# A change to a kernel

A Trainium2 kernel in raw Bass. Each change is traced through the code before it is run; then its result is given, and at the end why.

## The inputs

From the reference program:

~~~python
kernel_name = 'mk_metaformer_d2_conv_nhwc768_r4_fcccb0'
~~~

The reference program's inputs, by name, type and shape:

~~~text
x: float32 [8, 16, 16, 192]
L0_conv_qkv_w: float32 [576, 192]
L0_conv_qkv_b: float32 [576]
L0_conv_proj_w: float32 [192, 192]
L0_conv_proj_b: float32 [192]
L0_conv_rel_pos_h: float32 [27, 16]
L0_conv_rel_pos_w: float32 [27, 16]
L0_ffn_Wg: float32 [192, 8]
L0_ffn_bg: float32 [8]
L0_ffn_W1: float32 [8, 192, 768]
L0_ffn_b1: float32 [8, 768]
L0_ffn_W2: float32 [8, 768, 192]
L0_ffn_b2: float32 [8, 192]
L1_conv_qkv_w: float32 [144, 48]
L1_conv_proj_w: float32 [192, 192]
L1_conv_proj_b: float32 [192]
L1_ffn_gate_w: float32 [8, 192]
L1_ffn_w1: float32 [8, 192, 768]
L1_ffn_b1: float32 [8, 768]
L1_ffn_w2: float32 [8, 768, 192]
L1_ffn_b2: float32 [8, 192]
~~~

## The kernel

This version passes the check below. Parts that the changes do not touch are left out, as marked.

~~~python
from contextlib import ExitStack
import concourse.bass as bass
from concourse import mybir
F32 = mybir.dt.float32
F32R = mybir.dt.float32r
BF16 = mybir.dt.bfloat16
F16 = mybir.dt.float16
I32 = mybir.dt.int32
ALU = mybir.AluOpType
ACT = mybir.ActivationFunctionType
AX = mybir.AxisListType
P = 128
IMGS, SIDE, C = 8, 16, 192
PIX = SIDE * SIDE
T = IMGS * PIX
TILES = T // P
KC = 96
BLKS = 4
BT = T // BLKS
TPB = BT // P
NEG = -float(2 ** 30)
WS, NH, HD = 14, 12, 16
WA = WS * WS
WAH = WA // 2
# ... lines 25 to 27 left out
NB = 2 * NB1
PADS = 240
HG = 6
# ... lines 31 to 42 left out
DIL = (1, 2, 3)
GRP, GCH = 4, C // 4
SPU = 8
E, F, FT = 8, 768, 768 // P
SLOTS = 42
MT = (2 * T - E) // P + E
KA, KB = P, C - P
W1C, W2C = 2 * F, FT * C
LN_EPS = (1e-6, 1e-5, 1e-6, 1e-5)
def build(nc, a, out):
    ctx = ExitStack()
    with ctx:
        def sb(name, shape, dt=F32):
            return ctx.enter_context(nc.sbuf_tensor(name, shape, dt))
        def sem(name):
            return ctx.enter_context(nc.semaphore(name))
        def dram(name, shape):
            return nc.dram_tensor(name, shape, F32, kind="Internal").ap()
        qd = dram("qd", [BLKS, QDROWS, NH, BT])
# ... lines 62 to 68 stand in the diff
        xnT_v = xnT[0:KC, :].rearrange("p (k t) -> p k t", k=2)
        xn = sb("xn", [P, 2, TPB, C])
# ... lines 71 to 77 stand in the diff
        bg = [sb(f"bg{l}", [P, E]) for l in range(2)]
        b1s = [sb(f"b1s{l}", [P, E * FT]) for l in range(2)]
        bqk0 = sb("bqk0", [P, 3])
        stats = sb("stats", [P, BLKS, TPB, 6])
# ... lines 82 to 87 left out
        qq = sb("qq", [P, 6144], F32R)
        kk = sb("kk", [P, 6144], F32R)
        pk = sb("pk", [P, NH, PADS], F32R)
# ... lines 91 to 97 left out
        rt = sb("rt", [P, 2816])
# ... lines 99 to 101 left out
        ROUTE_STEPS = [0]
        ps = ctx.enter_context(nc.psum_tensor("ps", [P, 8, 512], F32))
        at = 0
        CST, CST_AT = {}, {}
# ... lines 106 to 109 left out
        ident = CST["ident"]
        trib, iotb, onesb, iotsb = (CST[n].bitcast(BF16) for n in ("tri", "iot", "ones", "slots"))
        maskb = CST["mask"].bitcast(BF16).rearrange("p (h n) -> p h n", h=2)
        def ar(word, shape, parts=P):
            n = 1
            for s in shape:
                n *= s
            v = arena[0:parts, word:word + n]
            names = "abcd"[:len(shape)]
            if len(shape) > 1:
                v = v.rearrange(f"p ({' '.join(names)}) -> p {' '.join(names)}",
                                **{k: s for k, s in zip(names, shape)})
            return v
        def xt_(word, shape, parts=P):
            n = 1
            for s in shape:
                n *= s
            v = xnT[0:parts, word:word + n]
            names = "abcd"[:len(shape)]
            if len(shape) > 1:
                v = v.rearrange(f"p ({' '.join(names)}) -> p {' '.join(names)}",
                                **{k: s for k, s in zip(names, shape)})
            return v
# ... lines 133 to 170 left out
        def s_(name):
            if name not in S:
                S[name] = sem(name)
            return S[name]
# ... lines 175 to 179 left out
        first, rest = range(1), range(1, BLKS)
# ... lines 181 to 269 left out
        def nx_copy(act, l, b):
# ... lines 271 to 276 left out
            for half in range(2):
                cols = slice(half * BT // 2, (half + 1) * BT // 2)
                nc.scalar.activation(xnTb[b % 2][:, :, cols], ps[0:KC, u:u + 2, cols], ACT.Copy)\
                    .then_inc(s_("nx_copied"), 1)
        def router_logits(pe, l, b, lo=0, hi=TPB):
# ... lines 282 to 290 left out
        def window_pieces(s):
            rest = s[:, 2 * WA:BT].rearrange("p (i n) -> p i n", i=2)
            return (s[:, 0:2 * WA].rearrange("p (i y x) -> p i y x", i=2, x=WS),
                    rest[:, :, 0:NBD].rearrange("p i (y x) -> p i y x", x=SIDE - WS),
                    rest[:, :, NBD:NB1].rearrange("p i (y x) -> p i y x", x=WS))
        def natural_pieces(s):
            v = s.rearrange("p (i y x) -> p i y x", i=2, y=SIDE)
            return v[:, :, 0:WS, 0:WS], v[:, :, :, WS:SIDE], v[:, :, WS:SIDE, 0:WS]
        ST, SM, PV, MISC = 0, 2, 5, 6
# ... lines 300 to 307 left out
        def misc_uses():
# ... lines 309 to 313 left out
            for b in range(BLKS):
                def at(s, slot):
# ... lines 316 to 338 left out
        FULL, EMPTIED, BEFORE, BANK = {}, {}, {}, {}
# ... lines 340 to 345 left out
        for kind, b, start, end in sorted(misc_uses(), key=lambda use: use[2]):
            if start < len(FRONT):
                bank = start % 8
            else:
                bank = min((MISC, MISC + 1), key=lambda k: busy[k][0])
# ... lines 351 to 359 left out
        def stores(kind):
            lo, hi = slice(0, H0), slice(H0, NH)
# ... lines 362 to 382 left out
        def attn0_sync(sp):
            def load(b, cc):
                G = b * CPB + cc
                if b:
                    sp.wait_ge(s_("st_done"), (G - CPB + 1) * HC * UNITS)
                else:
                    sp.wait_ge(s_("k_rows"), cc + 1)
                sp.wait_ge(s_(f"kept_a{b}"), 8 * 16)
                if cc >= 2:
                    sp.wait_ge(s_(f"kept_b{b}"), 8 * 16)
                hs = slice(cc * HC, (cc + 1) * HC)
                for r, lo, hi in ((0, 0, 32), (R_DUP, 0, HD), (R_REL2, 32, QLO), (R_LO, QLO, QDROWS)):
                    sp.dma_start(q0[r:r + hi - lo, cc].bitcast(F32), qd[b, lo:hi, hs]).then_inc(s_(f"chunk_in{cc}"), 16)
                for r, lo in ((R_HI, 0), (R_DUP, HD), (R_LO, 0)):
                    sp.dma_start(k0[r:r + HD, cc].bitcast(F32), kd[b, lo:lo + HD, hs]).then_inc(s_(f"chunk_in{cc}"), 16)
# ... lines 398 to 420 left out
        def attn0_pool(pool):
# ... lines 422 to 425 left out
            def heads_split(kind, b):
                m = int(kind[1])
                pool.wait_ge(s_(EMPTIED[kind, b][0]), EMPTIED[kind, b][1])
                if m < 2:
                    rows = P if m == 0 else P // 2
# ... lines 431 to 471 left out
        def attn0_vector(v):
# ... lines 473 to 486 left out
            def values(b, g):
                v.wait_ge(s_("misc_full"), FULL[f"v{g}", b])
                bank, hs = BANK[f"v{g}", b], slice(g * HG, (g + 1) * HG)
                bias = bv0[:].rearrange("p (h c) -> p h c", c=HD)[:, hs]
                nc.vector.tensor_tensor(v0[b % 2][0:WAH, 0:4, hs, 0:HD],
                                        ps[0:WAH, bank, 0:4 * KC].rearrange("p (k h c) -> p k h c", k=4, c=HD),
                                        bias[0:WAH].unsqueeze(1).broadcast_to([WAH, 4, HG, HD]), ALU.add)
                nc.vector.tensor_tensor(v0[b % 2][0:NB, 4, hs, 0:HD],
                                        ps[0:NB, bank, 4 * KC:5 * KC].rearrange("p (h c) -> p h c", c=HD),
                                        bias[0:NB], ALU.add).then_inc(s_("dve_emptied"), 1)
# ... lines 497 to 546 left out
            for b in range(BLKS):
                for s in range(STEPS):
                    H = b * NH + s
# ... lines 550 to 562 left out
        def attn0_tensor(pe):
# ... lines 564 to 599 left out
            def values(b, g):
                bank_free(pe, f"v{g}", b)
                for k in range(5):
                    rows = NB if k == 4 else WAH
                    for kc in range(2):
                        last = mm(ps[0:rows, BANK[f"v{g}", b], k * KC:(k + 1) * KC],
                                  xnTb[b % 2][:, kc, k * WAH:k * WAH + rows],
                                  wv0[:, kc, g * KC:(g + 1) * KC], start=kc == 0, stop=kc == 1)
                last.then_inc(s_("misc_full"), 1)
# ... lines 609 to 625 left out
            def scores(H, u):
                b, cc, j = H // NH, H // HC % CPB, H % HC
                if j == 0 and u == 0:
                    pe.wait_ge(s_(f"nm_in{cc}"), (b + 1) * 16)
                n = H * UNITS + u
                bank = ST + n % 2
                if n >= 2:
                    pe.wait_ge(s_("exp_done"), n - 1)
                q, k, p_ = q0[0:R_MAX + 1, cc, j], k0[0:R_MAX + 1, cc, j], pk[0:R_MAX + 1, cc * HC + j]
                if u < 2:
                    for c in range(2):
                        at = u * WA + c * WAH
                        last = mm(ps[0:WAH, bank, c * WA:(c + 1) * WA], k[:, at:at + WAH], q[:, u * WA:(u + 1) * WA],
                                  start=True, stop=True)
                else:
                    rhs = q[:, 2 * WA:BT]
                    mm(ps[0:NB, bank, 0:NB], k[:, 2 * WA:BT], rhs, start=True, stop=True)
                    for c in range(2):
                        last = mm(ps[0:NB, bank, (c + 1) * NB:(c + 2) * NB], p_[:, c * NB:(c + 1) * NB], rhs,
                                  start=True, stop=True)
                last.then_inc(s_("st_done"), 1)
# ... lines 647 to 795 left out
            for b in range(BLKS):
                for s in range(STEPS):
                    H = b * NH + s
# ... lines 799 to 817 left out
        def attn0_scalar(act):
            def exponentials(H, u):
                n = H * UNITS + u
                act.wait_ge(s_("st_done"), n + 1)
                if H >= EXPS and u == 0:
                    act.wait_ge(s_("pv_done"), (H - EXPS) // HP + 1)
                if u < 2:
                    e = nc.scalar.activation(pa[H % EXPS][0:WAH, u], ps[0:WAH, ST + n % 2, 0:2 * WA], ACT.Exp)
                else:
                    e = nc.scalar.activation(pb[H % EXPS][0:NB],
                                             ps[0:NB, ST + n % 2, 0:3 * NB].rearrange("p (c n) -> p c n", c=3), ACT.Exp)
                e.then_inc(s_("exp_done"), 1)
# ... lines 830 to 833 left out
            def round_heads(b, m):
# ... lines 835 to 837 left out
                bank = BANK[f"t{m}", b]
# ... lines 839 to 841 left out
            def copy_relative(b, m):
                rows = H0 * WS if m < 2 else P - HD // 2
# ... lines 844 to 910 left out
            for b in range(BLKS):
                for s in range(STEPS):
                    H = b * NH + s
# ... lines 914 to 926 left out
        RANKS, TOTALS, TABLES, PIECE = 5, 6, 7, 8
        DOWN, XT = 6, 7
        TRIPS = MT // 3
        COLS = 2 * TILES
# ... lines 931 to 962 left out
        def moe_vector(v, l):
            vec = nc.vector
            at = [0]
# ... lines 966 to 976 left out
            logits, masked, shifted, place, ex = (tmp(TILES, E) for _ in range(5))
# ... lines 978 to 982 left out
            pos, row, tile_, place_, slab = (tmp(COLS) for _ in range(5))
# ... lines 984 to 986 left out
            count = [l * ROUTE_STEPS[0]]
# ... lines 988 to 1001 left out
            for k, (src, value) in enumerate(((logits, top), (masked, second))):
# ... lines 1003 to 1007 left out
                if k == 0:
                    vec.tensor_tensor(shifted, logits, per_token(top), ALU.subtract).then_inc(s_("shifted"), 1)
# ... lines 1010 to 1012 left out
            vec.tensor_copy(totb[:], ps[:, TOTALS, 0:2].unsqueeze(2).broadcast_to([P, 2, P])).then_inc(s_("totals_out"), 1)
# ... lines 1014 to 1017 left out
            step(vec.tensor_tensor(below, CST["lt"].rearrange("p (a b) -> p a b", a=E),
                                   tiles.unsqueeze(1).broadcast_to([P, E, E]), ALU.mult))
# ... lines 1020 to 1031 left out
            def rows_hot(i):
                cs = slice(i * PIECE, (i + 1) * PIECE)
                return vec.tensor_tensor(rowhot[:, cs], iotb.unsqueeze(1).broadcast_to([P, PIECE, P]),
                                         place_[:, cs].unsqueeze(2).broadcast_to([P, PIECE, P]), ALU.is_equal)
            vec.tensor_tensor(ids, iotsb.unsqueeze(1).broadcast_to([P, COLS, SLOTS]),
                              slab.unsqueeze(2).broadcast_to([P, COLS, SLOTS]), ALU.is_equal).then_inc(s_("tilehot"), 1)
# ... lines 1038 to 1049 left out
            vec.tensor_scalar(gidx[:], table, -1.0, 0.0, ALU.add, ALU.max).then_inc(s_("routed"), 1)
# ... lines 1051 to 1068 left out
            n0 = l * MT
# ... lines 1070 to 1073 left out
            def result(n, trip, r):
                e = v.value_load(te[0:1, bass.ds(n - n0, 1)], min_val=0, max_val=E - 1)
                v.wait_ge(s_("down_done"), n + 1 + 2)
                v.wait_ge(s_(f"scattered{r}"), (trip + l * TRIPS) * 16)
                vec.tensor_tensor(ys[r], ps[:, DOWN, 0:C], b2s[:, e, :], ALU.add).then_inc(s_("y_ready"), 1)
# ... lines 1079 to 1093 left out
            v.wait_ge(s_("te_ready"), l + 1)
            for r in range(2):
                expert_weights(n0 + r, 0, r, False)
# ... lines 1097 to 1102 stand in the diff
                    if k:
                        v.wait_ge(s_("first_added"), l * BLKS + b + 1)
                    for t in range(b * TPB, (b + 1) * TPB):
                        last = vec.scalar_tensor_tensor(x_sb[:, t], yt[:, t, k], gw[:, k, t:t + 1], x_sb[:, t],
                                                        ALU.mult, ALU.add)
                    last.then_inc(s_("combined" if k else "first_added"), 1)
                if l == 0 and b % 2:
                    v.wait_ge(s_("combined"), b + 1)
                    ln_attn1(v, b // 2)
        def moe_tensor(pe, l):
            n0 = l * MT
            mm = nc.tensor.matmul
# ... lines 1115 to 1130 left out
            for h in range(2):
                last = mm(ps[:, RANKS, 0:COLS * E + E], totb[:, h], maskb[:, h], start=False, stop=h == 1,
                          skip_group_check=True)
# ... lines 1134 to 1147 left out
            def down(n, r):
                e = pe.value_load(te[0:1, bass.ds(n - n0, 1)], min_val=0, max_val=E - 1)
                pe.wait_ge(s_("hid_ready"), n + 1)
                pe.wait_ge(s_("y_ready"), n)
                for f in range(FT):
                    last = mm(ps[:, DOWN, 0:C], hidT[r][:, f, :], w2s[:, e, f, :], start=f == 0, stop=f == FT - 1)
                last.then_inc(s_("down_done"), 1)
            def body(trip, r, first, last_):
# ... lines 1156 to 1158 left out
                for f in range(FT):
                    mm(hidden(r, f), wcura[r][:, f * P:(f + 1) * P], xgT[:, 0, :], start=f < 2, stop=False,
                       skip_group_check=True)
                for f in range(FT):
                    rows = slice(f % 2 * KB, (f % 2 + 1) * KB)
# ... lines 1164 to 1174 left out
            down(n0 + MT - 1, 2)
        def moe_scalar(act, l):
            for b in (BLKS - 1,) if l == 0 else range(BLKS):
                nx_copy(act, l, b)
# ... lines 1179 to 1184 stand in the diff
                e = act.value_load(te[0:1, bass.ds(n - l * MT, 1)], min_val=0, max_val=E - 1)
                act.wait_ge(s_("up_done"), n + 1)
                act.wait_ge(s_("down_done"), n)
# ... lines 1188 to 1195 left out
        def moe_pool(pool, l):
# ... lines 1197 to 1200 left out
            def gather(n, r):
                nc.gpsimd.tensor_copy(gcur[:, r:r + 1], gidx[:, bass.ds(n - n0, 1)]).then_inc(s_("gcur_ready"), 1)
# ... lines 1203 to 1207 left out
            def scatter(n, r):
                pool.wait_ge(s_("y_ready"), n + 1)
                held(2, n)
                nc.gpsimd.tensor_copy(scur[:, r:r + 1], sidx[:, bass.ds(n - n0, 1)]).then_inc(s_("scur_ready"), 1)
# ... lines 1212 to 1216 left out
            n0 = l * MT
            for b in range(BLKS):
# ... lines 1219 to 1223 left out
                rows = xnd[l][b * BT:(b + 1) * BT].rearrange("(t p) c -> p t c", p=P)
                for cols, src in ((slice(0, C), slice(0, C)), (slice(C, 2 * P), slice(KA, C))):
                    pool.dma_start(rows[:, :, cols], normed(1, b)[:, :, src]).then_inc(s_(f"xn_kept{b % 2}"), 16)
# ... lines 1227 to 1231 left out
            def body(trip, r, first, last):
# ... lines 1233 to 1236 left out
                    gather(n + 3, r)
                if not first:
                    scatter(n - 1, (r - 1) % 3)
# ... lines 1240 to 1311 stand in the diff
            sp.wait_ge(s_("y1_out"), 16 * 12)
            flat = y1d.rearrange("s n c -> (s n c)").rearrange("(t p c) -> p t c", p=P, c=C)
            for b in range(BLKS):
# ... lines 1315 to 1418 stand in the diff
                u = b % 2 * 2
                nc.vector.tensor_tensor(xs, xs, ps[:, u:u + 2, 0:2 * C].rearrange("p h (t c) -> p h t c", t=2), ALU.add)\
                    .then_inc(s_("proj1_out"), 1)
                if b % 2:
# ... lines 1423 to 1459 stand in the diff
                    pe.wait_ge(s_("yT_ready"), b - 1)
                for k in range(2):
                    for j in range(TPB):
                        last = nc.tensor.transpose(ps[0:KC, 4 + b % 2 * 2 + k, j * P:(j + 1) * P],
                                                   yl[:, b * TPB + j, k * KC:(k + 1) * KC], ident)
# ... lines 1465 to 1477 stand in the diff
                if b < BLKS:
                    transpose(b)
                if b:
                    project(b - 1)
# ... lines 1482 to 1514 stand in the diff
                sp.dma_start(x_sb[:, b * TPB:(b + 1) * TPB, :],
                             a["x"].rearrange("(t p) c -> p t c", p=P)[:, b * TPB:(b + 1) * TPB, :])\
# ... lines 1517 to 1527 left out
            sp.dma_start(cpt[0:R_MAX + 1], a["cpad"][0:R_MAX + 1]).then_inc(s_("pad_in"), 16)
            sp.dma_start(kq[0:R_MAX + 1], a["kb0"]).then_inc(s_("pad_in"), 16)
# ... lines 1530 to 1536 stand in the diff
            moe_sync(sp, 0)
            attn1_sync(sp)
            moe_sync(sp, 1)
            for b in range(BLKS):
                sp.wait_ge(s_("combined"), BLKS + b + 1)
                sp.dma_start(out[b * BT:(b + 1) * BT].rearrange("(t p) c -> p t c", p=P),
                             x_sb[:, b * TPB:(b + 1) * TPB]).then_inc(s_("out"), 16)
            sp.wait_ge(s_("out"), 16 * BLKS)
        @block.vector
        def _(v):
# ... lines 1547 to 1549 left out
            nc.vector.tensor_scalar(keys, keys, HD ** -0.5, None, ALU.mult).then_inc(s_("wqk_ready"), 1)
            nc.vector.tensor_scalar(bqk0[P // 2:P, 1:2], bqk0[P // 2:P, 1:2], HD ** -0.5, None, ALU.mult)\
                .then_inc(s_("wqk_ready"), 1)
            nc.vector.tensor_scalar(bqk0[:, 2:3], bqk0[:, 2:3], HD ** -0.5, None, ALU.mult).then_inc(s_("wqk_ready"), 1)
# ... lines 1554 to 1558 left out
            nc.vector.tensor_scalar(kq[0:R_MAX + 1], kq[0:R_MAX + 1], HD ** -0.5, None, ALU.mult).then_inc(s_("pad_step"), 1)
# ... lines 1560 to 1562 left out
            nc.vector.tensor_tensor(kx[R_DUP:R_DUP + HD].bitcast(F32R), kq[R_DUP:R_DUP + HD], kx[R_DUP:R_DUP + HD],
                                    ALU.subtract).then_inc(s_("pad_step"), 1)
# ... lines 1565 to 1584 left out
        def _(act):
            attn0_scalar(act)
            moe_scalar(act, 0)
            attn1_scalar(act)
# ... lines 1589 to 1595 stand in the diff
            attn1_pool(pool)
            moe_pool(pool, 1)
INPUTS = ["x", "cst", "wqk0", "bqk0", "kb0", "cq", "ck", "cpad", "relh", "relw", "wv0", "bv0", "wqkv1", "wp0", "bp0", "wg0", "bg0",
# ... lines 1599 to 1606 left out
def layout(i):
# ... lines 1608 to 1611 left out
    def halves(w):
        return np.ascontiguousarray(w.reshape(2, KC, -1).transpose(1, 0, 2))
    def rows(b):
        return np.ascontiguousarray(np.broadcast_to(b.reshape(1, -1), (P, b.size)))
    w, b = i["L0_conv_qkv_w"], i["L0_conv_qkv_b"]
    cols = np.r_[0:H0 * HD, H0 * HD:C, C + H0 * HD:2 * C, C:C + H0 * HD]
# ... lines 1618 to 1624 left out
    for name, r in (("relh", i["L0_conv_rel_pos_h"]), ("relw", i["L0_conv_rel_pos_w"])):
        t = np.zeros((H0, HD, WS, H0, WS), f)
        for h in range(H0):
            for q in range(WS):
                for k in range(WS):
# ... lines 1630 to 1636 stand in the diff
    o["wqkv1"] = wd.reshape(KC, 3, KC)
    o["wg0"], o["bg0"] = halves(i["L0_ffn_Wg"]), rows(i["L0_ffn_bg"])
    o["wg1"], o["bg1"] = halves(i["L1_ffn_gate_w"].T), np.zeros((P, E), f)
# ... lines 1640 to 1659 left out
    py, px = np.divmod(np.arange(WA), WS)
# ... lines 1661 to 1664 left out
    edge = SIDE - WS
# ... lines 1666 to 1676 left out
    col = np.arange(2 * TILES * E)
# ... lines 1678 to 1685 left out
        np.eye(P, dtype=f), np.tile((E - e).astype(f), (P, 1)), np.tile((e[None, :] < e[:, None]).astype(f).reshape(-1), (P, 1)),
# ... lines 1687 to 1704 left out
~~~

## The check

Each version is built for the chip and then run in the instruction-level simulator with its race detector on. The run must end, and the outputs must be finite and agree with the reference within bounds. A version can fail by a data race, a semaphore race, a deadlock, NaN or inf, wrong values, a read of memory that it has not written, or a refusal by the build. The simulator fills memory that was never written with NaN and refuses most reads of bytes that still belong to an earlier tile.

## Change 1, to the kernel above

~~~diff
--- before.py
+++ after.py
@@ -62,7 +62,7 @@
         kd = dram("kd", [BLKS, 2 * HD, NH, BT])
         xnd = [dram(f"xnd{l}", [T, 2 * P]) for l in range(2)]
         yd = [dram(f"yd{l}", [2 * T, C]) for l in range(2)]
-        qkvd = dram("qkvd", [SPU * 3 * len(DIL), GRP, HD, PIX])
+        qkvd = dram("qkvd", [3 * len(DIL), HD, SPU, GRP, PIX])
         y1d = dram("y1d", [GRP * len(DIL) * SPU, PIX, HD])
         x_sb = sb("x_sb", [P, TILES, C])
         xnT = sb("xnT", [P, 4096])
@@ -71,7 +71,6 @@
         cst = sb("cst", [P, a["cst"].shape[1]])
         wv0 = sb("wv0", [KC, 2, C])
         wp = [sb(f"wp{l}", [KC + 1, 2, C]) for l in range(2)]
-        bp1 = sb("bp1", [P, C])
         bv0 = sb("bv0", [P, C])
         wqkv1 = sb("wqkv1", [KC, 3, KC])
         wg = [sb(f"wg{l}", [KC, 2, E]) for l in range(2)]
@@ -1097,6 +1096,8 @@
             gathered(n0)
             tripled(v, body)
             result(n0 + MT - 1, TRIPS - 1, 2)
+            if l == 0:
+                clear_columns(v)
             for b in range(BLKS):
                 v.wait_ge(s_(f"y_in{b}"), 16 * (l + 1))
                 for k in range(2):
@@ -1179,6 +1180,8 @@
             act.wait_ge(s_("shifted"), l + 1)
             nc.scalar.activation(rt[:, 4 * TILES * E:5 * TILES * E], rt[:, 2 * TILES * E:3 * TILES * E], ACT.Exp)\
                 .then_inc(s_("exp_gates"), 1)
+            if l == 0:
+                clear_edges(act)
             nc.scalar.activation(credit[0:1, 8:9], credit[0:1, 0:1], ACT.Gelu)
             def body(trip, r, first, last):
                 n = l * MT + trip * 3 + r
@@ -1240,72 +1243,93 @@
             tripled(pool, body)
             scatter(n0 + MT - 1, 2)
         QR = SIDE // 4
-        SLOTS1 = 10
-        QKV_STEPS = 24
         QPIX = QR * SIDE
+        QKV_UNITS = 12
         NEIGH = [(dy, dx) for dx in (0, -1, 1) for dy in (-1, 0, 1)]
         NN = len(NEIGH)
+        LAST_FIRST = range(len(DIL) - 1, -1, -1)
+        TERMS = 6
+        def position(i):
+            return len(DIL) - 1 - i
         def halo(d):
             return QR + 2 * d
         def columns(d, dx):
             return max(0, -dx * d), SIDE - d * abs(dx)
-        k1, v1 = [], []
+        k1, v1, k_edges = [], [], []
         at1 = 0
-        for views in (k1, v1):
-            for d in DIL:
-                views.append(ar(at1, [HD, halo(d), SIDE]))
-                at1 += HD * halo(d) * SIDE
-        halos = at1
-        q1 = [ar(at1 + i * HD * QPIX, [HD, QR, SIDE]) for i in range(3)]
-        at1 += 3 * HD * QPIX
-        stage = ar(at1, [SLOTS1, 2, PIX], KC)
-        acc = [ar(at1 + i * QPIX * HD, [QPIX * HD]) for i in range(3)]
-        prod = [xn[:, :, :, :].rearrange("p u t c -> p (u t c)")[:, 0:HD * QPIX], ar(at1 + SLOTS1 * BT, [HD * QPIX]),
-                xt_(2 * HD * QPIX, [HD * QPIX]), xt_(3 * HD * QPIX, [HD * QPIX])]
+        for d in DIL:
+            n = HD * halo(d) * SIDE
+            for views, home in ((k1, kk), (v1, qq)):
+                rows_ = home[:, at1:at1 + n].rearrange("p (c y x) -> p c y x", c=HD, x=SIDE)
+                views.append(rows_.bitcast(F32))
+                k_edges += [rows_[0:32, :, 0:d, :], rows_[96:P, :, QR + d:QR + 2 * d, :]]
+            at1 += n
+        q_home = [pk[:, :, :].rearrange("p h n -> p (h n)").bitcast(F32)[:, k * HD * QPIX:(k + 1) * HD * QPIX] for k in range(2)]
+        q_home.append(xn[:, :, :, :].rearrange("p u t c -> p (u t c)")[:, 0:HD * QPIX])
+        q1 = [home.rearrange("p (c y x) -> p c y x", c=HD, x=SIDE) for home in q_home]
+        stage = ar(0, [QKV_UNITS, GRP * PIX], KC)
+        prod = ar(QKV_UNITS * GRP * PIX, [NN, HD, QPIX])
+        term = [ar(k * HD * QPIX, [HD, QPIX]) for k in range(TERMS)]
+        second_term = ar(TERMS * HD * QPIX, [HD, QPIX])
+        acc = [ar((TERMS + 1 + i) * HD * QPIX, [QPIX * HD]) for i in range(3)]
         yl = xt_(0, [TILES, C])
         sc = [rt[:, i * NN * QPIX:(i + 1) * NN * QPIX] for i in range(3)]
         mx1 = rt[:, 3 * NN * QPIX:3 * NN * QPIX + QPIX]
         sm1 = [rt[:, 3 * NN * QPIX + (1 + i) * QPIX:3 * NN * QPIX + (2 + i) * QPIX] for i in range(3)]
-        yT = [rt[0:KC, u * 2 * BT:(u + 1) * 2 * BT].rearrange("p (k n) -> p k n", k=2) for u in range(2)]
-        def store_qkv(eng, pool, phase):
-            for t in range(phase * 8, phase * 8 + 8):
-                image, u, pair = t // 12, t % 12 // 2, t % 2
-                for g in range(2):
-                    if ((2 * t + g) % 3 == 2) != pool:
-                        continue
-                    n = image * 36 + u * 6
-                    eng.wait_ge(s_("qkv_staged"), t + 3)
-                    eng.dma_start(qkvd[n:n + 6, 2 * pair + g], stage[:, t % SLOTS1, g])\
-                        .then_inc(s_(f"qkv_out{int(pool)}{phase}"), 16)
-        def wait_for_qkv(eng, phase):
-            by_pool = sum(k % 3 == 2 for k in range(phase * 16, phase * 16 + 16))
-            eng.wait_ge(s_(f"qkv_out0{phase}"), 16 * (16 - by_pool))
-            eng.wait_ge(s_(f"qkv_out1{phase}"), 16 * by_pool)
+        yT = [rt[0:KC + 1, u * 2 * BT:(u + 1) * 2 * BT].rearrange("p (k n) -> p k n", k=2) for u in range(2)]
+        SCORES, SUMS = ((6, 7), (0, 1), (4, 5)), (2, 6, 0)
+        def unit_of(t):
+            phase, k = t // 8, t // 2 % 4
+            u = (2 - phase) * 4 + k
+            return u // 6, u % 6
+        def units_of(phase):
+            for k in range(4):
+                u = (2 - phase) * 4 + k
+                n0 = u * 6
+                cuts = sorted({n0, n0 + 6} | {n for n in range(n0 + 1, n0 + 6) if n % SPU == 0})
+                for lo, hi in zip(cuts, cuts[1:]):
+                    yield 4 * phase + k, lo, hi, lo - n0
+        STORES = [len(list(units_of(p))) for p in range(3)]
+        def store_qkv(eng, phase):
+            for unit, lo, hi, row in units_of(phase):
+                eng.wait_ge(s_("qkv_staged"), 2 * unit + 2)
+                to = qkvd[lo // SPU, :, lo % SPU:lo % SPU + hi - lo].rearrange("c b g x -> b c (g x)")
+                eng.dma_start(to, stage[row * HD:(row + hi - lo) * HD, unit]).then_inc(s_(f"qkv_out{phase}"), 16)
+        def load_qkv(eng, i, t):
+            d = DIL[i]
+            dst = (q1, k1, v1)[t]
+            src = qkvd[i * 3 + t].rearrange("c b g x -> (b g) c x")
+            edge = d if t else 0
+            for quarter in range(4):
+                lo = max(0, quarter * QR - edge)
+                hi = min(SIDE, (quarter + 1) * QR + edge)
+                row = lo - (quarter * QR - edge)
+                to = dst[i][quarter * 32:(quarter + 1) * 32, :, row:row + hi - lo, :]
+                eng.dma_start(to.rearrange("p c y x -> p c (y x)"), src[:, :, lo * SIDE:hi * SIDE])\
+                    .then_inc(s_(f"{'qkv'[t]}_in{i}"), 16)
+        def clear_edges(act):
+            zero = CST["lt"][:, 0:1]
+            for edge in k_edges:
+                parts = edge.shape[0]
+                nc.scalar.activation(edge, zero[0:parts].unsqueeze(2).unsqueeze(3).broadcast_to(list(edge.shape)), ACT.Copy)\
+                    .then_inc(s_("edges_clear"), 1)
+        def clear_columns(v):
+            rows_ = prod.rearrange("p n c (y x) -> p n (c y) x", x=SIDE)
+            d = max(DIL)
+            nc.vector.memset(rows_[:, 3:6, :, 0:d], 0.0)
+            nc.vector.memset(rows_[:, 6:9, :, SIDE - d:SIDE], 0.0)
         def attn1_sync(sp):
-            def load(i):
-                d = DIL[i]
-                for t, name, dst in ((0, "qk", q1), (1, "qk", k1), (2, "v", v1)):
-                    n = (i * 3 + t) * SPU
-                    src = qkvd[n:n + SPU].rearrange("b g c x -> (b g) c x")
-                    edge = d if t else 0
-                    for quarter in range(4):
-                        lo = max(0, quarter * QR - edge)
-                        hi = min(SIDE, (quarter + 1) * QR + edge)
-                        row = lo - (quarter * QR - edge)
-                        to = dst[i][quarter * 32:(quarter + 1) * 32, :, row:row + hi - lo, :]
-                        sp.dma_start(to.rearrange("p c y x -> p c (y x)"), src[:, :, lo * SIDE:hi * SIDE])\
-                            .then_inc(s_(f"{name}_in{i}"), 16)
-            store_qkv(sp, False, 0)
-            store_qkv(sp, False, 1)
-            sp.wait_ge(s_("halo_zero"), 2)
-            wait_for_qkv(sp, 0)
-            load(0)
-            store_qkv(sp, False, 2)
-            for i in (1, 2):
-                wait_for_qkv(sp, i)
-                load(i)
-            for i in range(3):
-                sp.wait_ge(s_("acc_ready"), i + 1)
+            store_qkv(sp, 0)
+            sp.wait_ge(s_("edges_clear"), len(k_edges))
+            sp.wait_ge(s_("qkv_out0"), 16 * STORES[0])
+            load_qkv(sp, 2, 1)
+            load_qkv(sp, 2, 2)
+            for i in (1, 0):
+                sp.wait_ge(s_(f"qkv_out{position(i)}"), 16 * STORES[position(i)])
+                for t in range(3):
+                    load_qkv(sp, i, t)
+            for i in LAST_FIRST:
+                sp.wait_ge(s_("acc_ready"), position(i) + 1)
                 for quarter in range(4):
                     dst = y1d.rearrange("(g i b) (q n) c -> i q b g (n c)", i=3, b=SPU, q=4)[i, quarter]
                     sp.dma_start(dst, acc[i][quarter * 32:(quarter + 1) * 32]).then_inc(s_("y1_out"), 16)
@@ -1315,104 +1339,100 @@
                 sp.dma_start(yl[:, b * TPB:(b + 1) * TPB], flat[:, b * TPB:(b + 1) * TPB])\
                     .then_inc(s_(f"yl_in{b}"), 16)
         def attn1_pool(pool):
-            pool.wait_ge(s_("y_ready"), MT)
-            nc.gpsimd.memset(ar(halos // 2, [halos // 2]), 0.0).then_inc(s_("halo_zero"), 1)
             for turn in range(2):
                 ln_power(pool, 2, range(2 * turn, 2 * turn + 2))
-            pool.wait_ge(s_("combined"), BLKS)
-            nc.gpsimd.memset(ar(0, [halos // 2]), 0.0).then_inc(s_("halo_zero"), 1)
-            for phase in range(3):
-                store_qkv(pool, True, phase)
-            pool.wait_ge(s_("halo_zero"), 2)
-            pool.wait_ge(s_("xn_ready"), 2 * BLKS)
-            for b in range(BLKS):
-                xs = x_sb[:, b * TPB:(b + 1) * TPB, :]
-                nc.gpsimd.tensor_tensor(xs, xs, bp1[:].unsqueeze(1).broadcast_to([P, TPB, C]), ALU.add)\
-                    .then_inc(s_("x_bias"), 1)
-            for i in range(3):
-                pool_values(pool, i)
-        def value_product(ops, i, n, to):
-            (dy, dx), d = NEIGH[n], DIL[i]
-            x0, w = columns(d, dx)
-            o = to.rearrange("p (y x c) -> p y x c", c=HD, x=SIDE)[:, :, x0:x0 + w, :]
-            weight = sc[i][:, n * QPIX:(n + 1) * QPIX].rearrange("p (y x) -> p y x", x=SIDE)[:, :, x0:x0 + w]
-            val = v1[i][:, :, d + dy * d:d + dy * d + QR, x0 + dx * d:x0 + dx * d + w]
-            return ops.tensor_tensor(o, val.rearrange("p c y x -> p y x c"),
-                                     weight.unsqueeze(3).broadcast_to([P, QR, w, HD]), ALU.mult)
-        def pool_values(pool, i):
-            pool.wait_ge(s_("norm"), 3 * (i + 1))
-            pool.wait_ge(s_(f"v_in{i}"), 4 * 16)
-            for n in range(NN):
-                m = i * NN + n
-                if i < 2:
-                    if m >= 2:
-                        pool.wait_ge(s_("pv_sum"), m - 1)
-                    value_product(nc.gpsimd, i, n, prod[2 + m % 2]).then_inc(s_("pv_pool"), 1)
-                elif n % 3 == 2:
-                    pool.wait_ge(s_("pv_sum"), 2 * NN + n // 3 * 2)
-                    value_product(nc.gpsimd, i, n, prod[3]).then_inc(s_("pv_pool"), 1)
-        def vector_values(v):
-            v.wait_ge(s_("v_in2"), 4 * 16)
-            for col in range(3):
-                to = prod[0 if col % 2 == 0 else 2]
-                if col:
-                    v.wait_ge(s_("pv_sum"), 2 * NN + col - 1)
-                    v.wait_ge(s_("pv_vector"), col)
-                value_product(nc.vector, 2, 3 * col, to).then_inc(s_("pair"), 1)
-                value_product(nc.vector, 2, 3 * col + 1, prod[1]).then_inc(s_("pair"), 1)
-                v.wait_ge(s_("pair"), 2 * col + 2)
-                x0, w = columns(DIL[2], NEIGH[3 * col][1])
-                a_, b_ = (t.rearrange("p (y x) -> p y x", y=QR)[:, :, x0 * HD:(x0 + w) * HD] for t in (to, prod[1]))
-                nc.vector.tensor_tensor(a_, a_, b_, ALU.add).then_inc(s_("pv_vector"), 1)
+            pool.wait_ge(s_("edges_clear"), len(k_edges))
+            pool.wait_ge(s_("qkv_out0"), 16 * STORES[0])
+            load_qkv(pool, 2, 0)
+            store_qkv(pool, 1)
+            store_qkv(pool, 2)
         def attn1_vector(v):
-            def product(i, n):
+            vec = nc.vector
+            def shifted(t, i, n):
                 d, (dy, dx) = DIL[i], NEIGH[n]
                 x0, w = columns(d, dx)
-                o = prod[n % 2].rearrange("p (c y x) -> p c y x", c=HD, x=SIDE)[:, :, :, x0:x0 + w]
-                key = k1[i][:, :, d + dy * d:d + dy * d + QR, x0 + dx * d:x0 + dx * d + w]
-                if n >= 2 or i:
-                    v.wait_ge(s_("qk_sum"), i * NN + n - 1)
-                nc.vector.tensor_tensor(o, q1[i][:, :, :, x0:x0 + w], key, ALU.mult).then_inc(s_("qk_prod"), 1)
-            def channel_sum(i, n):
+                return t[i][:, :, d + dy * d:d + dy * d + QR, x0 + dx * d:x0 + dx * d + w]
+            def in_columns(t, i, n):
                 x0, w = columns(DIL[i], NEIGH[n][1])
-                src = prod[n % 2].rearrange("p (c y x) -> p y x c", c=HD, x=SIDE)[:, :, x0:x0 + w, :]
-                o = sc[i][:, n * QPIX:(n + 1) * QPIX].rearrange("p (y x) -> p y x", x=SIDE)[:, :, x0:x0 + w]
-                v.wait_ge(s_("qk_prod"), i * NN + n + 1)
-                nc.vector.tensor_reduce(o, src, AX.X, ALU.add).then_inc(s_("qk_sum"), 1)
+                return t.rearrange("p c (y x) -> p c y x", x=SIDE)[:, :, :, x0:x0 + w]
+            def products(i, col):
+                pos = position(i)
+                if col == 0:
+                    v.wait_ge(s_(f"q_in{i}"), 4 * 16)
+                    v.wait_ge(s_(f"k_in{i}"), 4 * 16)
+                if pos:
+                    v.wait_ge(s_("qk_sum"), 3 * (pos - 1) + col + 1)
+                x0, w = columns(DIL[i], NEIGH[3 * col][1])
+                for n in range(3 * col, 3 * col + 3):
+                    last = vec.tensor_tensor(in_columns(prod[:, n], i, n), q1[i][:, :, :, x0:x0 + w], shifted(k1, i, n), ALU.mult)
+                last.then_inc(s_("qk_prod"), 1)
             def by_neighbour(s):
                 return s.rearrange("p (n x) -> p n x", n=NN)
             def scores(i):
-                v.wait_ge(s_(f"qk_in{i}"), 8 * 16)
-                for n in range(NN + 1):
-                    if n < NN:
-                        product(i, n)
-                    if n:
-                        channel_sum(i, n - 1)
-                v.wait_ge(s_("qk_sum"), (i + 1) * NN)
-                nc.vector.tensor_reduce(mx1, sc[i].rearrange("p (n x) -> p x n", n=NN), AX.X, ALU.max)\
-                    .then_inc(s_("soft"), 1)
-                v.wait_ge(s_("soft"), i + 1)
-                nc.vector.tensor_tensor(by_neighbour(sc[i]), by_neighbour(sc[i]),
-                                        mx1.unsqueeze(1).broadcast_to([P, NN, QPIX]), ALU.subtract)\
-                    .then_inc(s_("sc_ready"), 1)
+                pos = position(i)
+                v.wait_ge(s_("sc_copied"), pos + 1)
+                vec.tensor_reduce(mx1, sc[i].rearrange("p (n x) -> p x n", n=NN), AX.X, ALU.max).then_inc(s_("soft"), 1)
+                v.wait_ge(s_("soft"), pos + 1)
+                vec.tensor_tensor(by_neighbour(sc[i]), by_neighbour(sc[i]), mx1.unsqueeze(1).broadcast_to([P, NN, QPIX]),
+                                  ALU.subtract).then_inc(s_("sc_ready"), 1)
             def weights(i):
-                v.wait_ge(s_("ex_ready"), i + 1)
-                nc.vector.tensor_reduce(sm1[i], sc[i].rearrange("p (n x) -> p x n", n=NN), AX.X, ALU.add)\
-                    .then_inc(s_("norm"), 1)
-                v.wait_ge(s_("norm"), 3 * i + 1)
-                nc.vector.reciprocal(sm1[i], sm1[i]).then_inc(s_("norm"), 1)
-                v.wait_ge(s_("norm"), 3 * i + 2)
-                nc.vector.tensor_tensor(by_neighbour(sc[i]), by_neighbour(sc[i]),
-                                        sm1[i].unsqueeze(1).broadcast_to([P, NN, QPIX]), ALU.mult)\
-                    .then_inc(s_("norm"), 1)
-                v.wait_ge(s_("norm"), 3 * i + 3)
-            nc.vector.memset(rt[:, 0:3 * NN * QPIX], 0.0).then_inc(s_("sc_zero"), 1)
-            v.wait_ge(s_("sc_zero"), 1)
-            for i in range(3):
-                scores(i)
-                weights(i)
-            vector_values(v)
-            v.wait_ge(s_("x_bias"), BLKS)
+                pos = position(i)
+                v.wait_ge(s_("ex_ready"), pos + 1)
+                vec.tensor_reduce(sm1[i], sc[i].rearrange("p (n x) -> p x n", n=NN), AX.X, ALU.add).then_inc(s_("norm"), 1)
+                v.wait_ge(s_("norm"), 3 * pos + 1)
+                vec.reciprocal(sm1[i], sm1[i]).then_inc(s_("norm"), 1)
+                v.wait_ge(s_("norm"), 3 * pos + 2)
+                vec.tensor_tensor(by_neighbour(sc[i]), by_neighbour(sc[i]), sm1[i].unsqueeze(1).broadcast_to([P, NN, QPIX]),
+                                  ALU.mult).then_inc(s_("norm"), 1)
+                v.wait_ge(s_("norm"), 3 * pos + 3)
+            def value_product(i, n, to):
+                x0, w = columns(DIL[i], NEIGH[n][1])
+                weight = sc[i][:, n * QPIX:(n + 1) * QPIX].rearrange("p (y x) -> p y x", x=SIDE)[:, :, x0:x0 + w]
+                return vec.tensor_tensor(in_columns(to, i, n), shifted(v1, i, n),
+                                         weight.unsqueeze(1).broadcast_to([P, HD, QR, w]), ALU.mult)
+            made, pairs = [0], [0]
+            def next_term():
+                m = made[0]
+                made[0] += 1
+                if m >= TERMS:
+                    v.wait_ge(s_("pv_sum"), m - TERMS + 1)
+                return term[m % TERMS]
+            def values(i):
+                v.wait_ge(s_(f"v_in{i}"), 4 * 16)
+                if position(i) == 0:
+                    for phase in range(3):
+                        v.wait_ge(s_(f"qkv_out{phase}"), 16 * STORES[phase])
+                    for n in range(NN):
+                        value_product(i, n, next_term()).then_inc(s_("pv_term"), 1)
+                    return
+                for col in range(3):
+                    a_ = next_term()
+                    if pairs[0]:
+                        v.wait_ge(s_("paired"), pairs[0])
+                    value_product(i, 3 * col, a_)
+                    value_product(i, 3 * col + 1, second_term).then_inc(s_("pair"), 1)
+                    pairs[0] += 1
+                    v.wait_ge(s_("pair"), pairs[0])
+                    vec.tensor_tensor(in_columns(a_, i, 3 * col), in_columns(a_, i, 3 * col), in_columns(second_term, i, 3 * col),
+                                      ALU.add).then_inc(s_("pv_term"), 1)
+                    value_product(i, 3 * col + 2, next_term()).then_inc(s_("pv_term"), 1)
+            for i in (2, 1):
+                for col in range(3):
+                    products(i, col)
+            scores(2)
+            products(0, 0)
+            weights(2)
+            values(2)
+            products(0, 1)
+            products(0, 2)
+            scores(1)
+            weights(1)
+            values(1)
+            scores(0)
+            weights(0)
+            values(0)
+            for u in range(2):
+                vec.memset(rt[KC:KC + 1, u * 2 * BT:u * 2 * BT + BT], 1.0).then_inc(s_("y_ones"), 1)
             for b in range(BLKS):
                 v.wait_ge(s_("proj1_mm"), b + 1)
                 xs = x_sb[:, b * TPB:(b + 1) * TPB, :].rearrange("p (h t) c -> p h t c", h=2)
@@ -1423,37 +1443,53 @@
                     v.wait_ge(s_("proj1_out"), b + 1)
                     ln_moe(v, 1, range(b - 1, b + 1))
         def attn1_tensor(pe):
+            mm = nc.tensor.matmul
             for b in range(BLKS):
                 ln_transpose(pe, b)
-            with pe.Fori(0, 2) as image:
-                for u in range(6):
-                    for pair in range(2):
-                        pe.wait_ge(s_("tp_free"), 2 * pair + 2)
-                        pe.wait_ge(s_("qkv_staged"), image * 12 + u * 2 + pair + 1)
-                        for g in range(2):
-                            last = nc.tensor.matmul(ps[0:KC, 4 + pair, g * PIX:(g + 1) * PIX], wqkv1[:, u % 3, :],
-                                                    xnT_v[:, u // 3, bass.ds((2 * pair + g) * BT + image * PIX, PIX)],
-                                                    start=True, stop=True)
-                        last.then_inc(s_("qkv_mm"), 1)
-            def add_product(i, dx, source, first, last_):
-                x0, w = columns(DIL[i], dx)
-                for half in range(2):
-                    src = source.rearrange("p (h y n) -> p h y n", h=2, y=2)[:, half, :, x0 * HD:(x0 + w) * HD]
-                    dst = ps[:, i % 2 * 2 + half, :].rearrange("p (y n) -> p y n", y=2)[:, :, x0 * HD:(x0 + w) * HD]
-                    last = nc.tensor.matmul(dst, ident, src, start=first, stop=last_, skip_group_check=True)
-                last.then_inc(s_("pv_sum"), 1)
-            for i in range(2):
-                for n, (dy, dx) in enumerate(NEIGH):
-                    m = i * NN + n
-                    pe.wait_ge(s_("pv_pool"), m + 1)
-                    add_product(i, dx, prod[2 + m % 2], n == 0, n == NN - 1)
-            pe.wait_ge(s_("acc_ready"), 1)
-            for col in range(3):
-                dx = NEIGH[3 * col][1]
-                pe.wait_ge(s_("pv_vector"), col + 1)
-                add_product(2, dx, prod[0 if col % 2 == 0 else 2], col == 0, False)
-                pe.wait_ge(s_("pv_pool"), 2 * NN + col + 1)
-                add_product(2, dx, prod[3], False, col == 2)
+            for t in range(2 * QKV_UNITS):
+                image, u = unit_of(t)
+                pair = t % 2
+                if t < 2:
+                    pe.wait_ge(s_("tp_free"), 2 * pair + 2)
+                else:
+                    pe.wait_ge(s_("qkv_staged"), t - 1)
+                for g in range(2):
+                    at = (2 * pair + g) * BT + image * PIX
+                    last = mm(ps[0:KC, 4 + pair, g * PIX:(g + 1) * PIX], wqkv1[:, u % 3, :], xnT_v[:, u // 3, at:at + PIX],
+                              start=True, stop=True)
+                last.then_inc(s_("qkv_mm"), 1)
+            def channel_sums(i):
+                pos = position(i)
+                if pos == 2:
+                    pe.wait_ge(s_("qkv_staged"), 2 * QKV_UNITS)
+                for col in range(3):
+                    pe.wait_ge(s_("qk_prod"), 3 * pos + col + 1)
+                    to = ps[:, SCORES[pos][col // 2], col % 2 * 3 * QPIX:(col % 2 + 1) * 3 * QPIX]
+                    for c in range(HD):
+                        last = mm(to.rearrange("p (n x) -> p n x", n=3), ident, prod[:, 3 * col:3 * col + 3, c, :],
+                                  start=c == 0, stop=c == HD - 1)
+                    last.then_inc(s_("qk_sum"), 1)
+            made = [0]
+            def neighbour_sums(i):
+                pos = position(i)
+                terms = [n // 3 for n in range(NN)] if pos == 0 else [n // 2 for n in range(6)]
+                for k, col in enumerate(terms):
+                    m = made[0]
+                    made[0] += 1
+                    pe.wait_ge(s_("pv_term"), m + 1)
+                    x0, w = columns(DIL[i], NEIGH[3 * col][1])
+                    for half in range(2):
+                        cs = slice(half * HD // 2, (half + 1) * HD // 2)
+                        src = term[m % TERMS][:, cs].rearrange("p c (y x) -> p (c y) x", x=SIDE)[:, :, x0:x0 + w]
+                        dst = ps[:, SUMS[pos] + half, :].rearrange("p (r x) -> p r x", x=SIDE)[:, :, x0:x0 + w]
+                        last = mm(dst, ident, src, start=k == 0, stop=k == len(terms) - 1, skip_group_check=True)
+                    last.then_inc(s_("pv_sum"), 1)
+            channel_sums(2)
+            channel_sums(1)
+            neighbour_sums(2)
+            channel_sums(0)
+            neighbour_sums(1)
+            neighbour_sums(0)
             def transpose(b):
                 pe.wait_ge(s_(f"yl_in{b}"), 16)
                 if b >= 2:
@@ -1465,13 +1501,15 @@
                 last.then_inc(s_("yl_mm"), 1)
             def project(b):
                 pe.wait_ge(s_("yT_ready"), b + 1)
-                pe.wait_ge(s_("acc_ready"), 3)
+                if b < 2:
+                    pe.wait_ge(s_("y_ones"), b + 1)
+                    pe.wait_ge(s_("acc_ready"), 3)
                 if b >= 2:
                     pe.wait_ge(s_("proj1_out"), b - 1)
                 for j in range(TPB):
                     for k in range(2):
                         last = nc.tensor.matmul(ps[:, b % 2 * 2 + j // 2, j % 2 * C:(j % 2 + 1) * C],
-                                                yT[b % 2][:, k, j * P:(j + 1) * P], wp[1][0:KC, k, :],
+                                                yT[b % 2][0:KC + 1 - k, k, j * P:(j + 1) * P], wp[1][0:KC + 1 - k, k, :],
                                                 start=k == 0, stop=k == 1)
                 last.then_inc(s_("proj1_mm"), 1)
             for b in range(BLKS + 1):
@@ -1482,33 +1520,44 @@
         def attn1_scalar(act):
             for b in range(BLKS):
                 ln_copy(act, b)
-            for t in range(QKV_STEPS):
-                if t in (SLOTS1, SLOTS1 + 8):
-                    wait_for_qkv(act, 0 if t == SLOTS1 else 1)
+            for t in range(2 * QKV_UNITS):
                 act.wait_ge(s_("qkv_mm"), t + 1)
-                nc.scalar.activation(stage[:, t % SLOTS1].rearrange("p g n -> p (g n)"), ps[0:KC, 4 + t % 2, :], ACT.Copy)\
+                nc.scalar.activation(stage[:, t // 2, t % 2 * BT:(t % 2 + 1) * BT], ps[0:KC, 4 + t % 2, :], ACT.Copy)\
                     .then_inc(s_("qkv_staged"), 1)
-            wait_for_qkv(act, 2)
-            for i in range(3):
-                act.wait_ge(s_("sc_ready"), i + 1)
+            def copy_scores(i):
+                pos = position(i)
+                for bank, cols, count in ((SCORES[pos][0], slice(0, 6 * QPIX), 2), (SCORES[pos][1], slice(6 * QPIX, NN * QPIX), 3)):
+                    act.wait_ge(s_("qk_sum"), 3 * pos + count)
+                    last = nc.scalar.activation(sc[i][:, cols], ps[:, bank, 0:cols.stop - cols.start], ACT.Copy)
+                last.then_inc(s_("sc_copied"), 1)
+            def exponentials(i):
+                act.wait_ge(s_("sc_ready"), position(i) + 1)
                 nc.scalar.activation(sc[i], sc[i], ACT.Exp, scale=HD ** -0.5).then_inc(s_("ex_ready"), 1)
-                if i:
-                    value_sums(act, i - 1)
-            value_sums(act, 2)
+            def value_sums(i):
+                pos = position(i)
+                act.wait_ge(s_("pv_sum"), (9, 15, 21)[pos])
+                u = SUMS[pos]
+                nc.scalar.activation(acc[i].rearrange("p (x c) -> p c x", c=HD),
+                                     ps[:, u:u + 2, :].rearrange("p u (c x) -> p (u c) x", x=QPIX), ACT.Copy)\
+                    .then_inc(s_("acc_ready"), 1)
+            copy_scores(2)
+            exponentials(2)
+            copy_scores(1)
+            value_sums(2)
+            exponentials(1)
+            copy_scores(0)
+            exponentials(0)
+            value_sums(1)
+            value_sums(0)
             for b in range(BLKS):
                 act.wait_ge(s_("yl_mm"), b + 1)
                 if b >= 2:
                     act.wait_ge(s_("proj1_mm"), b - 1)
                 u = 4 + b % 2 * 2
                 for k in range(2):
-                    for o, s in zip(window_pieces(yT[b % 2][:, k]), natural_pieces(ps[0:KC, u + k, :])):
+                    for o, s in zip(window_pieces(yT[b % 2][0:KC, k]), natural_pieces(ps[0:KC, u + k, :])):
                         last = nc.scalar.activation(o, s, ACT.Copy)
                 last.then_inc(s_("yT_ready"), 1)
-        def value_sums(act, i):
-            act.wait_ge(s_("pv_sum"), (i + 1) * NN if i < 2 else 2 * NN + 6)
-            u = i % 2 * 2
-            nc.scalar.activation(acc[i].rearrange("p (h n) -> p h n", h=2), ps[:, u:u + 2, :], ACT.Copy)\
-                .then_inc(s_("acc_ready"), 1)
         @block.sync
         def _(sp):
             def load_x(b):
@@ -1530,7 +1579,7 @@
             small = [(wv0[:], "wv0"), (bv0[:], "bv0"), (wqkv1[:], "wqkv1")]
             for l in range(2):
                 small += [(wp[l][0:KC], f"wp{l}"), (wg[l][:], f"wg{l}"), (bg[l][:], f"bg{l}"), (b1s[l][:], f"b1_{l}")]
-            small += [(wp[0][KC:KC + 1, 0], "bp0"), (bp1[:], "bp1")]
+            small += [(wp[0][KC:KC + 1, 0], "bp0"), (wp[1][KC:KC + 1, 0], "bp1")]
             for t, name in small:
                 sp.dma_start(t, a[name]).then_inc(s_("small_in"), 16)
             attn0_sync(sp)
@@ -1589,7 +1638,7 @@
             moe_scalar(act, 1)
         @block.gpsimd
         def _(pool):
-            for k, (name, n) in enumerate((("qkv_staged", 2), ("down_done", 2))):
+            for k, (name, n) in enumerate((("down_done", 2),)):
                 nc.gpsimd.memset(credit[0:1, k:k + 1], 0.0).then_inc(s_(name), n)
             attn0_pool(pool)
             moe_pool(pool, 0)
@@ -1630,7 +1679,7 @@
                     t[h, :, q, h, k] = r[q - k + WS - 1]
         o[name] = t.reshape(P, WS, H0 * WS)
     o["wp0"], o["bp0"] = halves(i["L0_conv_proj_w"].T), i["L0_conv_proj_b"].reshape(1, C)
-    o["wp1"], o["bp1"] = halves(i["L1_conv_proj_w"].T), rows(i["L1_conv_proj_b"])
+    o["wp1"], o["bp1"] = halves(i["L1_conv_proj_w"].T), i["L1_conv_proj_b"].reshape(1, C)
     wd = np.zeros((2, GCH, 2, 3 * GCH), f)
     for j in range(2):
         wd[j, :, j] = i["L1_conv_qkv_w"].T
~~~

### Trace

1. The diff in order.
 - `qkvd` becomes [9, 16, 8, 4, 256]; `bp1` in SBUF goes.
 - `moe_vector` gains `clear_columns(v)` and `moe_scalar` gains `clear_edges(act)`, both for l == 0.
 - New views: k1 in `kk`, v1 in `qq`, q1 in `pk` and `xn`; `stage`, `prod`, `term`, `second_term` and `acc` in the arena; `yT` gets a 97th row.
 - `store_qkv`, `load_qkv` and `attn1_sync` are rewritten (`qkv_out0..2`, `q_in`, `k_in`, `v_in`, `edges_clear`).
 - `attn1_pool` keeps its two LN turns and now has the q load of i = 2 and two store phases.
 - `attn1_vector`: products, scores, weights, values, `y_ones`; semaphores `qk_prod`, `sc_copied`, `pv_term`, `pair`, `paired`.
 - `attn1_tensor`: unrolled qkv, channel sums on PE, neighbour sums, bias row in the projection.
 - `attn1_scalar`: 24 stagings, score copies, exponentials, value sums.
 - Loads: `bp1` goes to row KC of `wp[1]`. The `qkv_staged` credit goes. `layout` shrinks bp1 to [1, C].

2. Sizes. QR = 4, QPIX = 64, so HD*QPIX = 1024 words. k1 takes 16·16·(6+8+10) = 6144 words, exactly `kk`; v1 likewise fills `qq`. Two q views take 2048 of `pk`'s 2880, and the third takes 1024 of `xn`'s 1536. `stage` is 12·1024 = 12288 and `prod` is 9·1024 more, ending at 21504. The old `prod[1]` ended at 15360 + 5120 + 1024 = 21504 as well, so the arena holds it.

3. Store and load agreement. Phase 0 has u = 8..11, so n = 48..71. Cuts at 56 and 64 give 1+2+2+1 = 6 DMAs. The other phases are shifted by 24 and also give 6, so `STORES` = [6, 6, 6] and the waits are for 96. `unit_of(0)` is (1, 2), and `image*36 + u*6` = 48 matches n0. i = 2 reads qkvd[6..8], which is n = 48..71. For q of i = 2 the pool issues four loads, and `q_in2` reaches the awaited 64. The orders match.

4. Zeros. `CST["lt"][:, 0:1]` is e0 < e0, which is 0. `clear_edges` runs 6 activations per home, 12 in all, equal to `len(k_edges)`. Loads for quarter 0 start at row d and quarter 3 ends at row QR + d, so no edge is overwritten. `clear_columns` zeroes 3 columns; d runs 3, 2, 1, so unwritten columns stay zero. It follows `result(n0 + MT - 1, ...)`, whose `down_done` wait covers PE's last use of the expert weights. Whether experts of layer 0 keep working buffers in `kk` or `qq` stands in left-out lines.

5. Staging. For t = 0 and 1 PE waits `tp_free` 2 and 4; from t = 2 it waits `qkv_staged` ≥ t - 1, the staging of the same bank 4 + t%2 two trips back. With the credit gone, ACT's t-th staging makes the count t + 1. The middle trip t = 12 waits for 11, meaning t = 10 is copied. The last trip, t = 23, waits for 22. This closes without the credit.

6. PSUM banks. Scores use (6,7), (0,1), (4,5) and sums use 2-3, 6-7, 0-1. Is bank 6 overwritten before its scores are read? `neighbour_sums(1)` needs `pv_term` 10, issued after vector's `sc_copied` waits, so the copy is done. Banks 4-5 at position 2 wait for `qkv_staged` 24. In one bank, column 1's `start` clears only bits (the Trainium skill's PSUM page: bits, not data), and column 0's group is already finished.

7. Channel sums. Each column sum is 16 matmuls of 192 columns, 384 in the first bank. `copy_scores` waits 3·pos + 2 and then 3·pos + 3, matching `qk_sum`. `products(1, col)` waits `qk_sum` ≥ col + 1, so column col of `prod` has been read.

8. Terms at position 0. `values(2)` makes terms 0..8, and from m = 6 it waits `pv_sum` ≥ m - 5. PE's `neighbour_sums(2)` follows `channel_sums(1)` and needs only `pv_term`, so it supplies them. It is followed by `channel_sums(0)`, whose columns 1 and 2 come from vector after `values(2)`. No cycle appears.

9. Terms at position 1, `values(1)`. `pairs[0]` is 0 on entry.
 - col = 0: m = 9 waits `pv_sum` 4, which is met. `if pairs[0]:` is false. Two products go out, the second with `.then_inc(s_("pair"), 1)`. `pairs[0]` becomes 1 and `v.wait_ge(s_("pair"), pairs[0])` passes at 1. The add carries `.then_inc(s_("pv_term"), 1)`, then product 2 does too.
 - col = 1: `next_term()` has m = 11 and waits `pv_sum` 6, met. Now `v.wait_ge(s_("paired"), pairs[0])` asks for `paired` ≥ 1.

10. Who increments `paired`? The add, which finishes reading `second_term`, increments only `pv_term`. The products increment `pair` or `pv_term`. In the diff's attention lines PE increments `qkv_mm`, `qk_sum`, `pv_sum`, `yl_mm` and `proj1_mm`; ACT increments `edges_clear`, `qkv_staged`, `sc_copied`, `ex_ready`, `acc_ready` and `yT_ready`. The credits name only `down_done`. `s_` would create `paired` at the wait with value 0. The name is new in this diff and distinct from `pair`, so no printed line ever raises it.

11. Consequence. Vector stops at col = 1 with `pv_term` at 9 + 2 = 11. PE in `neighbour_sums(1)` takes 2 terms and waits for 12. ACT waits at `pv_sum` 15 in `value_sums(1)`, as its exponentials for i = 0 also need vector's `scores(0)`. Sync waits for `acc_ready` 2. Nothing else can free vector.

12. Remaining places. `y_ones` rises to 2 and is awaited as 1 and 2. `wp[1]` row 96 is loaded from the [1, C] bias under `small_in`, the count of that list unchanged. The acc layout "(x c)" matches `y1d`. These are reached only after the stop.

13. Weighing. Steps 2 to 8 show no earlier failure in printed lines. The possible overlap in `kk`/`qq` depends on unseen lines. The wait on `paired` is met on every schedule, with no producer, so the forecast is a run that never ends.

Verdict before the run: it deadlocks (chance of passing: 4 in 100).

### Result

The version deadlocked.

~~~text
DeadlockException: Deadlock detected!
simulate(): machine quiescent with 57 timeline(s) still parked — deadlock:
  core 0 I-1750: parked on SemWait { wait: SyncWait { sync_type: semaphore, id: 212, ant_name: Some("paired"), wait_mode: sem_ge_imm, wait_value: Some(1), wait_reg: None }, receive_overhead_ns: 7 }
  core 0 I-353: parked on SemWait { wait: SyncWait { sync_type: semaphore, id: 156, ant_name: Some("acc_ready"), wait_mode: sem_ge_imm, wait_value: Some(2), wait_reg: None }, receive_overhead_ns: 0 }
  core 0 I-5701: parked on SemWait { wait: SyncWait { sync_type: semaphore, id: 209, ant_name: Some("pv_term"), wait_mode: sem_ge_imm, wait_value: Some(12), wait_reg: None }, receive_overhead_ns: 29 }
[cut]
~~~

## Trying a fix

Steps 9 to 11 found this: I-1750 is Vector's wait for `paired` at 1, I-353 sync's for `acc_ready` at 2, I-509-like details are cut, and I-209 is no instruction; I-353's neighbour waits for `pv_term` 12. The preceding add already raises `pv_term`, so that count can guard `second_term`.

~~~diff
--- before.py
+++ after.py
@@ -1409,5 +1409,5 @@
                     a_ = next_term()
                     if pairs[0]:
-                        v.wait_ge(s_("paired"), pairs[0])
+                        v.wait_ge(s_("pv_term"), made[0] - 1)
                     value_product(i, 3 * col, a_)
                     value_product(i, 3 * col + 1, second_term).then_inc(s_("pair"), 1)
~~~

After `next_term()`, `made[0] - 1` equals the terms issued before this one: 11, 13, 15, 17 and 19 at the five waits. Each increment comes from an earlier Vector instruction, including the add that read `second_term`, so no wait depends on PE's next term. No semaphore or space is added. What remains is a race or wrong value in later code that the stop hid, some of it left out; a pass is likely. Chance of passing: 80 in 100.

The patched version passed the check.

The run confirms that the wait on `paired` was the deadlock and that nothing later fails the check; the patched version was not run on a chip. It cures the fault but adds more order than needed: `made[0] - 1` also counts the third product, which never touches `second_term`, so the next pair also waits for that product. The phrase "I-509-like details are cut" has no support: no printed line names such an instruction. Nor does the message show that I-209 is no instruction: 209 in it is the id of `pv_term`, and its printed waiter is I-5701.

## Why change 1 failed

A wait for more than 0 needs a producer of exactly the name it waits on, and `paired` has none; the rule comes from the code and the message. Before the change, `vector_values` waited on `pv_vector`, which its own add incremented, so the reuse of a product buffer was guarded by a count that rose. The patched wait again names a count that includes the add, the last reader of `second_term`. A chip would hang too, as the Trainium skill's hang-debugging page lists unsatisfiable semaphore waits as a cause.

The trace in hindsight. The trace's verdict was right. Step 10 decided it, after step 9 located the first wait that asks for 1. Step 11 is false in "ACT waits at `pv_sum` 15 in `value_sums(1)`": ACT issues `exponentials(0)` first, which waits for `sc_ready` ≥ 3, and the third increment comes from `scores(0)`, after `values(1)`. ACT therefore stops before `value_sums(1)`. Step 12 is false in "These are reached only after the stop": sync issues the `wp[1]` bias load before `attn0_sync(sp)`, and ACT writes the first accumulator in `value_sums(2)` before `exponentials(1)`, which `values(1)` depends on; the `y_ones` waits do come after the stop. Step 13's "met on every schedule" holds only in the sense of reached: the wait on `paired` is never satisfied. Step 4 left the use of `kk` and `qq` by layer 0 experts to left-out lines; the patched version's pass shows no clash that the checker reports. The same pass supports the closings of steps 5 to 8 in the simulator.

To carry over. When a change rewrites a hand-synchronised loop, match each newly named wait to an increment of exactly that name, and evaluate guards such as `if pairs[0]:` to find the first trip on which the wait asks for more than 0.
